# A change to a kernel

A Trainium2 kernel in raw Bass. Each change is traced through the code before it is run; then its result is given, and at the end why.

## The inputs

From the reference program:

~~~python
kernel_name = 'mk_cond_seq_d2_seqx_r2_c563f6'
~~~

The reference program's inputs, by name, type and shape:

~~~text
x: float32 [8, 512, 512]
cond_2048: float32 [8, 1024]
mask_BxSx1_fk1: float32 [8, 512, 1]
mask_BxS_ff1: float32 [8, 512]
L0_cond_ln_w: float32 [512]
L0_cond_ln_b: float32 [512]
L0_cond_Wq: float32 [512, 512]
L0_cond_bq: float32 [512]
L0_cond_Wk: float32 [512, 512]
L0_cond_bk: float32 [512]
L0_cond_Wv: float32 [512, 512]
L0_cond_bv: float32 [512]
L0_cond_W_emb: float32 [1024, 1024]
L0_cond_b_emb: float32 [1024]
L0_cond_ln2_w: float32 [512]
L0_cond_ln2_b: float32 [512]
L0_cond_W_out: float32 [512, 512]
L0_cond_b_out: float32 [512]
L1_cond_norm_w: float32 [512]
L1_cond_norm_b: float32 [512]
L1_cond_q_w: float32 [512, 512]
L1_cond_q_b: float32 [512]
L1_cond_k_w: float32 [512, 512]
L1_cond_k_b: float32 [512]
L1_cond_v_w: float32 [512, 512]
L1_cond_v_b: float32 [512]
L1_cond_emb_w: float32 [1024, 1024]
L1_cond_emb_b: float32 [1024]
L1_cond_sb_norm_w: float32 [512]
L1_cond_sb_norm_b: float32 [512]
L1_cond_out_w: float32 [512, 512]
L1_cond_out_b: float32 [512]
~~~

## The kernel

This version passes the check below. Parts that the changes do not touch are left out, as marked.

~~~python
from contextlib import ExitStack
import concourse.bass as bass
from concourse import mybir
ALU = mybir.AluOpType
ACT = mybir.ActivationFunctionType
AX = mybir.AxisListType
F32 = mybir.dt.float32
FR = mybir.dt.float32r
B, T, D, TE = 8, 512, 512, 1024
NT = T // 128
NC = D // 128
EPS = 1e-5
NEG = 1000000.0
H0, H1 = 8, 16
NG = 4
RM, RX, RE = 96, 98, 100
ADD = (("dve",) * 4, ("pool",) * 4, ("pool", "dve", "pool", "dve"))
class Counter:
    def __init__(self, handle):
        self.h, self.n = handle, 0
    def add(self, k):
        self.n += k
        return (self, self.n)
class Queues:
    def __init__(self, nc, ctx):
        self.nc, self.ctx, self.sems = nc, ctx, {}
        self.q = {e: [] for e in ("pe", "act", "dve", "pool", "sp")}
        self.seen = {e: {} for e in self.q}
    def sem(self, name):
        if name not in self.sems:
            self.sems[name] = Counter(self.ctx.enter_context(self.nc.semaphore("s_" + name)))
        return self.sems[name]
    def put(self, eng, fn, waits=(), sig=None):
        need = []
        for w in flat(waits):
            if self.seen[eng].get(w[0], 0) < w[1]:
                self.seen[eng][w[0]] = w[1]
                need.append(w)
        s = self.sem(sig) if sig else None
        step = 16 if eng == "sp" else 1
        self.q[eng].append((fn, need, s, step))
        return s.add(step) if s else None
    def run(self, eng, e):
        for fn, need, s, step in self.q[eng]:
            for c, v in need:
                e.wait_ge(c.h, v)
            ins = fn(e)
            if s:
                ins.then_inc(s.h, step)
def flat(ws):
    for w in ws:
        if w is None:
            continue
        if isinstance(w, tuple):
            yield w
        else:
            yield from flat(w)
def raw32(ap):
    return ap.bitcast(F32) if ap.dtype == FR else ap
class Ring:
    def __init__(self, bufs):
        self.bufs = bufs
        self.free = [(i, []) for i in range(len(bufs))]
    def take(self):
        assert self.free, "taken again before its readers were queued"
        i, w = self.free.pop(0)
        return i, self.bufs[i], w
    def release(self, i, *ticks):
        self.free.append((i, list(ticks)))
def interleave(*gens):
    live = [[g, (b - a) / total, a] for g, total, a, b in gens if g is not None]
    while live:
        it = min(live, key=lambda x: x[2])
        try:
            it[2] += next(it[0]) * it[1]
        except StopIteration:
            live.remove(it)
def chain(*gens):
    for g in gens:
        if g is not None:
            yield from g
def cond_two_layers(nc, A, out):
    ctx = ExitStack()
    with ctx:
        Q = Queues(nc, ctx)
        put = Q.put
        def sb(name, shape, dt=F32, c=ctx):
            return c.enter_context(nc.sbuf_tensor(name, shape, dt))
        md = nc.dram_tensor("mask_scratch", [2, B, T], F32, kind="Internal").ap()
        qkd = nc.dram_tensor("stack_scratch", [2, 2, 2, 128, T], F32, kind="Internal").ap()
        x1d = nc.dram_tensor("x1_scratch", [B, T, D], F32, kind="Internal").ap()
# ... lines 92 to 96 left out
        yb = sb("yb", [128, NT, D])
        sTh = sb("sTh", [128, NC, T], FR)
        sTl = sb("sTl", [128, NC, T], FR)
        tb = sb("tb", [128, D])
        ub = sb("ub", [128, D])
        vt = Ring([sb("vt0", [128, D]), sb("vt1", [128, D])])
        wr = Ring([sb(f"wr{i}", [128, D]) for i in range(4)])
# ... lines 104 to 107 left out
        mhalf = sb("mhalf", [128, NT])
        cols = sb("cols", [128, 24])
# ... lines 110 to 112 left out
        mod = sb("mod", [128, 2, NC, B])
# ... lines 114 to 118 left out
        ve = sb("ve", [128, 2, NT])
        rs = sb("rs", [128, 2, NT])
        nm = sb("nm", [128, 2, NT])
        c0 = ExitStack()
        mB = Ring([sb("mB0", [128, T], c=c0)])
        ET = sb("ET", [128, NC, T], c=c0)
# ... lines 125 to 128 left out
        eq = sb("eq", [128, NT, D], c=c0)
# ... lines 130 to 141 left out
        yrc = sb("yrc", [128, 4], c=c0)
        c0.close()
        c1 = ctx
        Qs = [sb(f"Qs{i}", [128, 4, T], FR, c=c1) for i in range(2)]
        Ks = [sb(f"Ks{i}", [128, 4, T], FR, c=c1) for i in range(2)]
# ... lines 147 to 154 left out
        ps = [ctx.enter_context(nc.psum_tensor(f"ps{i}", [128, 512], F32)) for i in range(8)]
        work = Ring([ps[0], ps[1]])
        aux = Ring([ps[2], ps[3], ps[4]])
        aux2 = Ring([ps[5], ps[6], ps[7]])
        sbank = Ring([ps[2], ps[3]])
        tbank = Ring([ps[4], ps[5]])
        PV, DEN = ps[6], ps[7]
        t_c = put("pool", lambda e: e.memset(ones[:], 1.0), sig="ones")
        t_c0 = put("pool", lambda e: e.memset(ident[:], 0.0), sig="const")
        t_id = put("pool", lambda e: e.affine_select(out=ident[:], in_=ident[:], compare_op=ALU.not_equal,
                                                     fill=1.0, base=0, pattern=[[-1, 128]],
                                                     channel_multiplier=1), [t_c0], sig="const")
        t_mh = put("pool", lambda e: e.memset(mhalf[:], -0.5), sig="const")
        def load(name, dst, src, waits=()):
            dst, src = raw32(dst), raw32(src)
            return put("sp", lambda e: e.dma_start(dst, src), waits, sig=name)
        t_mk = load("l_mk", mk[:], A["mk"])
        t_cT = load("l_cT", cT[:], A["cT"])
        t = put("act", lambda e: e.activation(cS[:], cT[:], ACT.Tanh, scale=0.5), [t_cT], "c_tanh")
        t2 = put("dve", lambda e: e.tensor_scalar(cU[:], cT[:], 0.5, None, ALU.mult), [t_cT], "c_half")
        t_cS = put("dve", lambda e: e.scalar_tensor_tensor(out=cS[:], in0=cS[:], scalar=1.0, in1=cU[:],
                                                           op0=ALU.add, op1=ALU.mult), [t, t2], "c_silu")
        state = {"mod": [], "lnb": [], "cols": [], "bv": [], "bo": [], "bq": [], "bk": [], "w": {},
                 "lnb_use": []}
        wfree = {n: [] for n in "qkvo"}
        yfree = {"yb": [], "sT": [], "t": [], "s": []}
        stored = {}
        def prep_cols(L):
            t = load(f"l_cols{L}", cols[:, 0:16], A[f"cols{L}"], [state["cols"]])
            i, lb, lw = vt.take()
            for c in range(NC):
                tl = put("dve", lambda e, c=c: e.tensor_scalar(lb[:, c * 128:(c + 1) * 128], ident[:], 0.0,
                                                               cols[:, 4 + c:5 + c], ALU.mult, ALU.add),
                         [t, t_id, lw], "lnb_b")
            state["cols_in"], state["lnb_in"] = t, tl
            state["lnb"] = [i, lb]
            state["cols"], state["lnb_use"] = [tl], []
        def prep_cols_end():
            vt.release(state["lnb"][0], *state["lnb_use"])
        def prep_w(L, n, bk=None):
            bk = bk or work
            fold = n != "o"
            i, bank, bw = bk.take() if fold else (None, None, [])
            for kt_ in range(NC):
                j, raw, rw = wr.take()
                tr = load(f"l_w{j}", raw[:], A[f"W{n}{L}"][kt_ * 128:(kt_ + 1) * 128, :], rw)
                sc = cols[:, kt_:kt_ + 1] if fold else 1.0
                hi, lo = Wh[n][:, kt_, :], Wl[n][:, kt_, :]
                th = put("act", lambda e, a=hi, r=raw, s=sc: e.activation(a, r[:], ACT.Identity, scale=s),
                         [tr, state["cols_in"], wfree[n]], f"w_hi")
                tl = put("dve", lambda e, a=lo, h=hi, r=raw, s=sc: e.scalar_tensor_tensor(
                    out=a, in0=r[:], scalar=s, in1=h.bitcast(F32), op0=ALU.mult, op1=ALU.subtract),
                    [tr, th, state["cols_in"], wfree[n]], "w_lo")
                if fold:
                    tm = put("pe", lambda e, k=kt_, r=raw, b_=bank, lb=state["lnb"][1]: e.matmul(
                        b_[:], lb[:, k * 128:(k + 1) * 128], r[:], start=(k == 0), stop=(k == NC - 1)),
                        [tr, state["lnb_in"], bw], "w_bias")
                    wr.release(j, th, tl, tm)
                else:
                    wr.release(j, th, tl)
                yield 1.0
            wfree[n] = []
            state["w"][n] = [th, tl]
            state["cols"] += [th, tl]
            if not fold:
                tb_ = load(f"l_bo", boB[:], A[f"bo{L}"].partition_broadcast(128), [state["bo"]])
                state["bo_in"], state["bo"] = tb_, []
                return
            state["lnb_use"] += [tm]
            dst = bvB if n == "v" else bqB
            if n == "v" or (n == "q" and L == 0):
                tb_ = load(f"l_b{n}", dst[:], A[f"b{n}{L}"].partition_broadcast(128), [state["b" + n]])
                ta = put("dve", lambda e, d=dst, b_=bank: e.tensor_tensor(d[:], b_[:], d[:], ALU.add),
                         [tb_, tm], "b_row")
                bk.release(i, ta)
                state["b" + n + "_in"], state["b" + n] = ta, []
            else:
                col = bqc if n == "q" else bkc
                j, raw, rw = wr.take()
                tb_ = load(f"l_w{j}", raw[:], A[f"b{n}{L}"].partition_broadcast(128), rw)
                ta = put("dve", lambda e, r=raw, b_=bank: e.tensor_tensor(r[:], b_[:], r[:], ALU.add),
                         [tb_, tm], "b_row")
                bk.release(i, ta)
                for c in range(NC):
                    td = put("dve", lambda e, r=raw, c=c: e.tensor_tensor(
                        r[:, c * 128:(c + 1) * 128], r[:, c * 128:(c + 1) * 128], ident[:], ALU.mult),
                        [ta, t_id], "b_diag")
                tc = put("dve", lambda e, r=raw, k=col: e.tensor_reduce(
                    k[:], r[:].rearrange("p (c n) -> p c n", c=NC), AX.X, ALU.add),
                    [td, state["b" + n]], "b_col")
                wr.release(j, tc)
                state["b" + n + "_in"], state["b" + n] = tc, []
            yield 1.0
        def prep_mod(L, bk=None):
            bk = bk or work
            for half in range(2):
                i, bank, bw = bk.take()
                for k in range(8):
                    j, raw, rw = wr.take()
                    tr = load(f"l_w{j}", raw[:], A[f"We{L}"][k * 128:(k + 1) * 128, half * 512:(half + 1) * 512], rw)
                    tm = put("pe", lambda e, k=k, r=raw, b_=bank: e.matmul(
                        b_[0:B, :], cS[:, k, :], r[:], start=(k == 0), stop=(k == 7)), [tr, t_cS, bw], "e_mm")
                    wr.release(j, tm)
                    yield 0.9
                j, raw, rw = wr.take()
                tb_ = load(f"l_w{j}", raw[0:B, :], A[f"be{L}"][half * 512:(half + 1) * 512].partition_broadcast(B), rw)
                ta = put("dve", lambda e, r=raw, b_=bank: e.tensor_tensor(r[0:B, :], b_[0:B, :], r[0:B, :], ALU.add),
                         [tb_, tm], "e_row")
                bk.release(i, ta)
                i, bank, bw = bk.take()
                for c in range(NC):
                    tt = put("pe", lambda e, c=c, r=raw, b_=bank: e.transpose(
                        b_[:, c * B:(c + 1) * B], r[0:B, c * 128:(c + 1) * 128], ident[0:B, 0:B]),
                        [ta, t_id, bw], "e_tr")
                wr.release(j, tt)
                src = bank[:, 0:NC * B].rearrange("p (c b) -> p c b", c=NC)
                if half == 0:
                    t1 = put("dve", lambda e, s=src: e.tensor_scalar(mod[:, 0], s, 1.0, 0.5, ALU.add, ALU.mult),
                             [tt, state["mod"]], "e_mod")
                    bk.release(i, t1)
                else:
                    for c in range(NC):
                        t2 = put("dve", lambda e, c=c, s=src: e.tensor_scalar(
                            mod[:, 1, c, :], s[:, c, :], 0.5, None, ALU.mult), [tt, state["mod"]], "e_mod")
                    bk.release(i, t2)
                    for c in range(NC):
                        t3 = put("dve", lambda e, c=c: e.scalar_tensor_tensor(
                            out=mod[:, 1, c, :], in0=mod[:, 0, c, :], scalar=cols[:, 12 + c:13 + c],
                            in1=mod[:, 1, c, :], op0=ALU.mult, op1=ALU.add), [t1, t2, state["cols_in"]], "e_mod")
                    for c in range(NC):
                        t3 = put("dve", lambda e, c=c: e.tensor_scalar(
                            mod[:, 0, c, :], mod[:, 0, c, :], cols[:, 8 + c:9 + c], None, ALU.mult),
                            [t3, state["cols_in"]], "e_mod")
                    state["mod_in"], state["mod"] = t3, []
                    state["cols"] += [t3]
                yield 0.9
        lnpar = [0]
        lnfree = {0: [], 1: []}
        def norm(src, dst, tin, nm_, res):
            p = lnpar[0] % 2
            lnpar[0] += 1
            for t in range(NT):
                ta = put("dve", lambda e, t=t: e.bn_stats(st[:, p, t, :], src[:, t, :]), [tin[t]], "ln_st")
                yield 0.4
                tg = put("dve", lambda e, t=t: e.bn_aggr(mv[:, p, t, :], st[:, p, t, :]), [ta, lnfree[p]], "ln_mv")
            tv = put("dve", lambda e: e.tensor_scalar(ve[:, p, :], mv[:, p, :, 1], EPS, None, ALU.add), [tg], "ln_ve")
            tn = put("dve", lambda e: e.tensor_scalar(nm[:, p, :], mv[:, p, :, 0], -1.0, None, ALU.mult), [tg], "ln_nm")
            tr = put("pool", lambda e: e.tensor_tensor(rs[:, p, :], ve[:, p, :], mhalf[:], ALU.pow), [tv, t_mh], "ln_rs")
            tn = put("pool", lambda e: e.tensor_tensor(nm[:, p, :], nm[:, p, :], rs[:, p, :], ALU.mult), [tn, tr], "ln_nr")
            yield 0.2
            for t in range(NT):
                res.append(put("pool", lambda e, t=t: e.tensor_scalar(
                    dst[:, t, :], src[:, t, :], rs[:, p, t:t + 1], nm[:, p, t:t + 1], ALU.mult, ALU.add),
                    [tn], nm_))
                yield 0.3
            lnfree[p] = [res[-1]]
        def turn(bank, srcs, waits, name):
            for t, s in enumerate(srcs):
                r = put("pe", lambda e, t=t, s=s: e.transpose(bank[:, t * 128:(t + 1) * 128], s, ident[:]),
                        [waits, t_id], name)
            return r
        def product(bank, lh, ll, rh, rl, waits, name, kw=None):
            for k in range(NC):
# ... lines 318 to 322 left out
                yield r
        xs = {"free": [], "T": None}
        def xbuf(L, b):
            return xin if L == 0 or b % 2 == 0 else vf
        def load_x(L, b, waits):
            src = A["x"] if L == 0 else x1d
            xs["in", L, b] = load(f"l_x{b % 2}", xbuf(L, b)[:],
                                  src[b].rearrange("(t p) d -> p t d", p=128), waits)
        def norm_x(L, b):
            buf = xbuf(L, b)
            xs["n", L, b] = []
            yield from norm(buf, buf, [xs["in", L, b]] * NT, "xn", xs["n", L, b])
        def turn_x(L, b):
            buf = xbuf(L, b)
            xt = []
            for c in range(NC):
                i, bank, bw = work.take()
                tt = turn(bank, [buf[:, t, c * 128:(c + 1) * 128] for t in range(NT)], [xs["n", L, b], bw], "xn_tr")
                th = put("act", lambda e, c=c, b_=bank: e.copy(xTh[:, c, :], b_[:]), [tt, xs["free"]], "xT_hi")
                yield 0.3
                tl = put("dve", lambda e, c=c, b_=bank: e.tensor_tensor(
                    xTl[:, c, :], b_[:], xTh[:, c, :].bitcast(F32), ALU.subtract), [tt, th, xs["free"]], "xT_lo")
                work.release(i, th, tl)
                xt.append([th, tl])
                yield 0.5
            xs["turned", L, b] = [tt]
            xs["T"] = xt
            if L == 0 and b + 1 < B:
                load_x(0, b + 1, [tt])
        def channel_major(n, g):
            return (lambda k: Wh[n][:, k, g * 128:(g + 1) * 128], lambda k: Wl[n][:, k, g * 128:(g + 1) * 128],
                    lambda k: xTh[:, k, :], lambda k: xTl[:, k, :])
        def token_major(n, t):
            return (lambda k: xTh[:, k, t * 128:(t + 1) * 128], lambda k: xTl[:, k, t * 128:(t + 1) * 128],
                    lambda k: Wh[n][:, k, :], lambda k: Wl[n][:, k, :])
        ys = {}
        def norm_y(L, b, ty):
            ys["n"] = []
            yield from norm(yb, yb, ty, "yn", ys["n"])
        def add_bo(t):
            j, xt, tx = ys["x", t]
            ys["x", t] = (j, xt, put("pool", lambda e: e.tensor_tensor(xt[:], xt[:], boB[:], ALU.add),
                                     [tx, state["bo_in"]], "xb"))
        def silu_y(L, b):
            bk = aux2 if L == 0 else work
            ys["T"] = []
            xsrc = A["x"] if L == 0 else x1d
            for t in range(NT):
                j, xt, xw = wr.take()
                ys["x", t] = (j, xt, load(f"l_w{j}", xt[:], xsrc[b, t * 128:(t + 1) * 128, :], xw))
            for c in range(NC):
                i, bank, bw = bk.take()
                tt = turn(bank, [yb[:, t, c * 128:(c + 1) * 128] for t in range(NT)], [ys["n"], bw], "yn_tr")
                ta = put("act", lambda e, c=c, b_=bank: e.activation(
                    tb[:], b_[:], ACT.Tanh, scale=mod[:, 0, c, b:b + 1], bias=mod[:, 1, c, b:b + 1]),
                    [tt, state["mod_in"], yfree["t"]], "y_tanh")
                yield 0.3
                tu = put("dve", lambda e, c=c, b_=bank: e.tensor_scalar(
                    ub[:], b_[:], mod[:, 0, c, b:b + 1], mod[:, 1, c, b:b + 1], ALU.mult, ALU.add),
                    [tt, ta, state["mod_in"], yfree["s"]], "y_u")
                bk.release(i, ta, tu)
                tsf = put("dve", lambda e: e.scalar_tensor_tensor(out=ub[:], in0=tb[:], scalar=1.0, in1=ub[:],
                                                                 op0=ALU.add, op1=ALU.mult), [ta, tu], "y_s")
                yfree["t"] = [tsf]
                yield 0.3
                tsh = put("act", lambda e, c=c: e.copy(sTh[:, c, :], ub[:]),
                          [tsf, yfree["sT"]], "s_hi")
                tsl = put("pool", lambda e, c=c: e.tensor_tensor(sTl[:, c, :], ub[:], sTh[:, c, :].bitcast(F32),
                                                                 ALU.subtract), [tsf, tsh, yfree["sT"]], "s_lo")
                yfree["s"] = [tsl]
                ys["T"].append([tsh, tsl])
                yield 0.2
                if L == 1:
                    add_bo(c)
            yfree["yb"] = [tt]
            state["mod"] = [ta, tu]
        def out_y(L, b, tiles):
            bk = aux2 if L == 0 else work
            for t in tiles:
                if L == 0:
                    add_bo(t)
                j, xt, tx = ys["x", t]
                i, bank, bw = bk.take()
                for tm in product(bank, lambda k, t=t: sTh[:, k, t * 128:(t + 1) * 128],
                                  lambda k, t=t: sTl[:, k, t * 128:(t + 1) * 128],
                                  lambda k: Wh["o"][:, k, :], lambda k: Wl["o"][:, k, :],
                                  [state["w"]["o"], bw], "o_mm", ys["T"]):
                    yield 0.65
                to = put("dve", lambda e, x=xt, b_=bank: e.tensor_tensor(x[:], b_[:], x[:], ALU.add), [tm, tx], "o_add")
                bk.release(i, to)
                dst = x1d if L == 0 else out
                tst = load(f"st{j}", dst[b, t * 128:(t + 1) * 128, :], xt[:], [to])
                wr.release(j, tst)
                stored.setdefault((L, b), []).append(tst)
            state["bo"] = [tx]
            yfree["sT"] = [tm]
            wfree["o"] = [tm]
        f0 = {"ET": [], "E": [], "v": [], "eq": [], "A": [], "qs": {0: [], 1: []}, "ks": {0: [], 1: []}}
# ... lines 421 to 425 left out
        def load_m0(b):
            im, mrow_, mw = mB.take()
            r0["m", b] = (im, mrow_, load("l_mB", mrow_[:], A["m0"][b].partition_broadcast(128), mw))
# ... lines 429 to 516 left out
        def state0(b):
# ... lines 518 to 547 left out
            f0["Aw"] = [tl2]
        def y0(b):
            held = None
            for g in range(NC + 1):
                nxt = None
                if g < NC:
                    i, bank, bw = aux.take()
                    tt = turn(bank, [eq[:, t, g * 128:(g + 1) * 128] for t in range(NT)], [r0["eq", b], bw], "q_tr")
                    jh, ah, wh_ = qh.take()
                    jl, al, wl_ = ql.take()
                    th = put("act", lambda e, a=ah, b_=bank: e.copy(a[:], b_[:]), [tt, wh_], "qT_hi")
                    yield 0.3
                    tl = put("dve", lambda e, a=al, h=ah, b_=bank: e.tensor_tensor(
                        a[:], b_[:], h[:].bitcast(F32), ALU.subtract), [tt, th, wl_], "qT_lo")
                    aux.release(i, th, tl)
                    nxt = (g, jh, ah, jl, al, th, tl)
                    yield 0.5
                if held is not None:
                    hg, jh, ah, jl, al, th, tl = held
                    for half in range(2):
                        i, bank, bw = aux2.take()
                        def f(e, half=half, g=hg, b_=bank, ah=ah, al=al):
                            for u in range(2):
                                t = 2 * half + u
                                n, o = slice(t * 128, (t + 1) * 128), b_[:, u * 130:(u + 1) * 130]
                                e.matmul(o, ah[:, n], Ah[:, g, :], start=True, stop=False)
                                e.matmul(o, ah[:, n], Al[:, g, :], start=False, stop=False)
                                r = e.matmul(o, al[:, n], Ah[:, g, :], start=False, stop=True)
                            return r
                        tm = put("pe", f, [th, tl, r0["A", b], bw], "y_mm")
                        y3 = bank[:, 0:260].rearrange("p (u n) -> p u n", u=2)
                        tr = put("dve", lambda e, y3=y3: e.reciprocal(
                            yrc[:].rearrange("p (u h) -> p u h", u=2), y3[:, :, 128:130]),
                            [tm, f0.get("yrc", [])], "y_rc")
                        o4 = yb[:, 2 * half:2 * half + 2, hg * 128:(hg + 1) * 128]
                        ty = put("dve", lambda e, o4=o4, y3=y3: e.tensor_tensor(
                            o4.rearrange("p u (h d) -> p u h d", h=2),
                            y3[:, :, 0:128].rearrange("p u (h d) -> p u h d", h=2),
                            yrc[:].rearrange("p (u h) -> p u h", u=2).unsqueeze(3).to_broadcast([128, 2, 2, 64]),
                            ALU.mult), [tr, yfree["yb"]], "y_sc")
                        aux2.release(i, ty)
                        f0["yrc"] = [ty]
                        yield 0.45
                    qh.release(jh, tm)
                    ql.release(jl, tm)
                held = nxt
            f0["eq"] = [tt]
            f0["A"] = [tm]
            r0["y", b] = [ty] * NT
        s1 = {"stack": {0: [], 1: []}, "qsg": [], "ksg": [], "v": [], "Ps": [], "yT": [], "dT": [], "nx": {0: [], 1: []},
              "mr": [], "rd": [], "nxd": [], "pv": [], "den": []}
        r1 = {}
        mf = {}
        def begin1(after):
            im, mt_, mw = vt.take()
            mrow, mrh, mrl = mt_[0:B, :], sg["q"][0:B, 0, :], sg["q"][0:B, 1, :]
            tm_ = load("l_mr", mrow, A["m1"], mw)
            t1 = put("dve", lambda e: e.tensor_scalar(mrow, mrow, 1.0, NEG, ALU.subtract, ALU.mult), [tm_], "mr")
            t2 = put("act", lambda e: e.copy(mrh, mrow), [t1, after], "mr_hi")
            t3 = put("dve", lambda e: e.tensor_tensor(mrl, mrow, mrh.bitcast(F32), ALU.subtract),
                     [t1, t2, after], "mr_lo")
            mf["m"] = [load("l_mrs0", md[0], mrh, [t2]), load("l_mrs1", md[1], mrl, [t3])]
            s1["qsg"] = mf["m"]
            vt.release(im, t2, t3)
            for i in range(2):
                ta = put("dve", lambda e, i=i: e.memset(Qs[i][RM:RM + 32].bitcast(F32), 1.0), after, "st_set")
                tb_ = put("dve", lambda e, i=i: e.memset(Ks[i][RM:RM + 32].bitcast(F32), 1.0), after, "st_set")
                s1["stack"][i] = [ta, tb_]
            mf["after"] = after
        def v1(b, tiles=range(NT)):
            for t in tiles:
                i, bank, bw = work.take()
                for tm in product(bank, *token_major("v", t), [state["w"]["v"], bw], "v_mm", xs["T"]):
                    yield 0.65
                j, vb, vw = vt.take()
                ta = put("dve", lambda e, v=vb, b_=bank: e.tensor_tensor(v[:], b_[:], bvB[:], ALU.add),
                         [tm, state["bv_in"], vw], "v_add")
                work.release(i, ta)
                yield 0.2
                tv = put("act", lambda e, v=vb, t=t: e.activation(
                    xbuf(1, b)[:, t, :], v[:], ACT.Identity, scale=mk[:, b, t:t + 1]),
                    [ta, t_mk1, xs["turned", 1, b], mf["after"]], "v_out")
                vt.release(j, tv)
            wfree["v"] = [tm]
            r1["v", b] = [tv]
        def qk1(b, g):
            par = (4 * b + g) % 2
            for n in "qk":
                col = bqc if n == "q" else bkc
                i, bank, bw = work.take()
                for tm in product(bank, *channel_major(n, g), [state["w"][n], bw], n + "_mm", xs["T"]):
                    yield 0.65
                hi, lo = sg[n][:, 0, :], sg[n][:, 1, :]
                th = put("act", lambda e, a=hi, b_=bank, c=col: e.activation(
                    a, b_[:], ACT.Identity, bias=c[:, g:g + 1]),
                    [tm, s1[n + "sg"], mf["after"], state["b" + n + "_in"]], n + "_hi")
                yield 0.3
                tl = put("dve", lambda e, a=lo, h=hi, b_=bank, c=col: e.scalar_tensor_tensor(
                    out=a, in0=b_[:], scalar=c[:, g:g + 1], in1=h.bitcast(F32),
                    op0=ALU.add, op1=ALU.subtract), [tm, th, s1[n + "sg"], mf["after"]], n + "_lo")
                work.release(i, th, tl)
                ts = load(f"stq_{n}{par}", qkd[par, "qk".index(n)].rearrange("s p n -> p s n"), sg[n][:],
                          [th, tl, r1.get(("ld", n, par))])
                s1[n + "sg"] = [ts]
                r1[n, b, g] = ts
            if g == NG - 1:
                xs["free"] = [tm]
        def stack1(b, g):
            par = (4 * b + g) % 2
            free = [s1["stack"][par], mf["after"]]
            r1["stack", b, g] = []
            for n, S, rows in (("q", Qs[par], (0, 0, 1)), ("k", Ks[par], (0, 1, 0))):
                for r, p in enumerate(rows):
                    td = load(f"stk{n}{par}", S[32 * r:32 * r + 32, :, :],
                              qkd[par, "qk".index(n), p].rearrange("(j r) n -> r j n", r=32),
                              [r1[n, b, g], free])
                r1["ld", n, par] = [td]
                r1["stack", b, g].append(td)
            if g < 2:
                td = load(f"stm{par}", Ks[par][RM:RM + 2, :, :],
                          md[:, b, :].unsqueeze(1).to_broadcast([2, 4, T]), [mf["m"], free])
                r1["stack", b, g].append(td)
        def max1(b, g):
            par = (4 * b + g) % 2
            for j in range(4):
                for t in range(NT):
                    i, bank, bw = sbank.take()
                    tm = put("pe", lambda e, j=j, t=t, b_=bank: e.matmul(
                        b_[:], Qs[par][0:RX, j, t * 128:(t + 1) * 128], Ks[par][0:RX, j, :], start=True, stop=True),
                        [r1["stack", b, g], bw], "S")
                    tx = put("dve", lambda e, j=j, t=t, b_=bank: e.tensor_reduce(
                        nx[:, par, j * NT + t:j * NT + t + 1], b_[:], AX.X, ALU.max, negate=True),
                        [tm, s1["nx"][par], mf["after"]], "S_max")
                    sbank.release(i, tx)
                    yield 0.216
            yield 0.3
            i, bank, bw = sbank.take()
            tt = put("pe", lambda e, b_=bank: e.transpose(b_[0:16, 0:128], nx[:, par, :], ident[:]), [tx, bw], "nx_tr")
            th = put("act", lambda e, b_=bank: e.copy(nxh[:], b_[0:16, 0:128]), [tt, s1["nxd"]], "nx_hi")
            yield 0.1
            tl = put("dve", lambda e, b_=bank: e.tensor_tensor(
                nxl[:], b_[0:16, 0:128], nxh[:].bitcast(F32), ALU.subtract),
                [tt, th, s1["nxd"]], "nx_lo")
            sbank.release(i, th, tl)
            s1["nx"][par] = [tt]
            for r, src in ((RX, nxh), (RX + 1, nxl)):
                td = load(f"nxd{par}", Qs[par][r:r + 1, :, :].rearrange("p j (t n) -> p (j t) n", t=NT),
                          src[:], [th, tl, tm])
            s1["nxd"] = [td]
            r1["nx", b, g] = [td]
        def att1(b, g, after_st):
            par = (4 * b + g) % 2
            prev = None
            def pv(m, pb, te):
                def f(e, m=m, pb=pb):
                    for j in range(4):
                        h = 4 * g + j
                        r = e.matmul(PV[32 * j:32 * j + 32, :], xbuf(1, b)[:, m, h * 32:(h + 1) * 32], pb[:, j, :],
                                     start=(m == 0), stop=(m == NT - 1))
                    return r
                return put("pe", f, [te, r1["v", b], s1["pv"]], "PV")
            def add(j, m, acc, pb, pte, tk):
                eng = ADD[m - 1][j]
                return put(eng, lambda e: e.tensor_tensor(acc[:, j, :], acc[:, j, :], pb[:, j, :], ALU.add),
                           [pte[j], tk[j]], f"Ps_{eng}")
            tk = None
            for m in range(NT + 1):
                if m < NT:
                    ip, pb, pw = Pb.take()
                    te = []
                    for j in range(4):
                        i, bank, bw = tbank.take()
                        tm = put("pe", lambda e, j=j, m=m, b_=bank: e.matmul(
                            b_[:], Ks[par][0:RE, j, m * 128:(m + 1) * 128], Qs[par][0:RE, j, :], start=True, stop=True),
                            [r1["nx", b, g], bw], "ST")
                        te.append(put("act", lambda e, j=j, b_=bank, pb=pb: e.activation(
                            pb[:, j, :], b_[:], ACT.Exp), [tm, pw, mf["after"]], "P"))
                        tbank.release(i, te[-1])
                        yield 0.216
                        if m >= 2:
                            tk[j] = add(j, m - 1, pk, prev[2], prev[3], tk)
                    if m == NT - 1:
                        s1["stack"][par] = [tm]
                        if after_st is not None:
                            after_st()
                if prev is not None:
                    pm, pip, ppb, pte = prev
                    tpv = pv(pm, ppb, pte)
                    yield 1.1
                    if pm == 0:
                        ik, pk, tk = pip, ppb, [tpv] * 4
                    elif m < NT:
                        Pb.release(pip, tpv, *tk)
                if m < NT:
                    prev = (m, ip, pb, te)
            for j in range(4):
                tk[j] = add(j, NT - 1, pk, ppb, pte, tk)
            Pb.release(pip, tpv, *tk)
            iy, yT, yw = vt.take()
            tcy = put("act", lambda e: e.copy(yT[:], PV[:]), [tpv, yw], "yT")
            if g == NG - 1 and b + 2 < B:
                load_x(1, b + 2, [tpv, stored[0, b + 2]])
            r1["tail", b, g] = (iy, yT, tcy, tk, ik, pk)
        def tail1(b, g):
            iy, yT, tcy, tps, ik, pk = r1["tail", b, g]
            yield 0.2
            ta = turn(PV, [yT[:, t * 128:(t + 1) * 128] for t in range(NT)], [tcy], "y1_tr")
            vt.release(iy, ta)
            yield 0.1
            ty = put("act", lambda e: e.copy(yb[:, :, g * 128:(g + 1) * 128],
                                             PV[:].rearrange("p (t n) -> p t n", t=NT)), [ta, yfree["yb"]], "y1")
            s1["pv"] = [ty]
            yield 0.9
            def f(e):
                for j in range(4):
                    r = e.matmul(DEN[32 * j:32 * j + 32, :], sel[:, 4 - g:36 - g], pk[:, j, :],
                                 start=(g == 0), stop=(g == NG - 1))
                return r
            td = put("pe", f, [tps, s1["den"], t_sel], "den")
            Pb.release(ik, td)
            yield 1.1
            if g == NG - 1:
                idt, dT, dw = vt.take()
                tcd = put("act", lambda e: e.copy(dT[:], DEN[:]), [td, dw], "dT")
                yield 1.0
                tb_ = turn(DEN, [dT[:, t * 128:(t + 1) * 128] for t in range(NT)], [tcd], "d1_tr")
                vt.release(idt, tb_)
                tr = put("dve", lambda e: e.reciprocal(
                    rd[:].rearrange("p t g j -> p t j g"),
                    DEN[:].rearrange("p (t j l) -> p t j l", t=NT, j=4)[:, :, :, 0:4]),
                    [tb_, s1["rd"], mf["after"]], "rd")
                s1["den"] = [tr]
                ys_ = []
                for t in range(NT):
                    ys_.append(put("dve", lambda e, t=t: e.tensor_tensor(
                        yb[:, t, :].rearrange("p (h l) -> p h l", h=H1),
                        yb[:, t, :].rearrange("p (h l) -> p h l", h=H1),
                        rd[:, t, :, :].rearrange("p g j -> p (g j)").unsqueeze(2).to_broadcast([128, H1, 32]),
                        ALU.mult), [ty, tr], "y1_sc"))
                s1["rd"] = [ys_[-1]]
                yield 0.8
                yield from norm_y(1, b, ys_)
        def run(*gs):
            for _ in chain(*gs):
                pass
        load_x(0, 0, [])
        load_m0(0)
        prep_cols(0)
        interleave((chain(prep_w(0, "k"), turn_x(0, 0)), 8.2, 0, 1), (norm_x(0, 0), 3.0, 0, 0.3))
        mask_m0(0)
        for b in range(B):
            past, first = b >= 1, b == 0
            interleave((k0(b), 10.4, 0, 1), (y0(b - 1) if past else None, 6.8, 0.05, 1),
                       (norm_x(0, b + 1) if b + 1 < B else None, 3.0, 0.3, 0.9),
                       (chain(prep_w(0, "v", aux2), prep_w(0, "q", aux2)) if first else None, 10.0, 0.2, 1))
            if first:
                prep_cols_end()
            interleave((v0(b), 11.6, 0, 1), (turn_e0(b), 3.2, 0.1, 0.8),
                       (norm_y(0, b - 1, r0["y", b - 1]) if past else None, 3.0, 0, 0.8),
                       (prep_w(0, "o", aux2) if first else None, 4.0, 0, 1))
            interleave((q0(b), 11.6, 0, 1), (state0(b), 2.6, 0.35, 1),
                       (silu_y(0, b - 1) if past else None, 3.2, 0, 0.75),
                       (prep_mod(0, aux2) if first else None, 16.2, 0, 1))
            interleave((out_y(0, b - 1, range(NT)) if past else None, 10.4, 0.05, 1),
                       (turn_x(0, b + 1) if b + 1 < B else None, 3.2, 0, 0.9))
        t_mk1 = load("l_mk1", mk[:], A["mk1"], [r0["v", B - 1]])
        load_x(1, 0, [stored[0, 0], xs["turned", 0, B - 1]])
        prep_cols(1)
        interleave((chain(prep_w(1, "q"), prep_w(1, "k"), prep_w(1, "v")), 15.0, 0, 1), (y0(B - 1), 6.8, 0, 0.6),
                   (norm_x(1, 0), 3.0, 0.1, 0.5))
        prep_cols_end()
        after = list(flat([f0["A"], f0["E"], f0["v"], f0["eq"], f0["ET"], f0["yrc"], f0["ks"][0], f0["ks"][1],
                           r0["krc", B - 1], f0["Aw"], state["bq"], state["bk"]]))
        t_sel = put("pool", lambda e: e.memset(sel[:], 0.0), after, "sel")
        t_sel = put("pool", lambda e: e.memset(sel[:, 4:5], 1.0), [t_sel], "sel")
        begin1(after)
        load_x(1, 1, [stored[0, 1], after])
        interleave((chain(turn_x(1, 0), qk1(0, 0)), 9.0, 0, 1),
                   (chain(norm_y(0, B - 1, r0["y", B - 1]), silu_y(0, B - 1)), 6.2, 0, 1))
        stack1(0, 0)
        interleave((chain(v1(0), qk1(0, 1)), 15.6, 0, 1), (out_y(0, B - 1, range(NT)), 10.4, 0.2, 1))
        stack1(0, 1)
        last_psum = [w for r in (aux, aux2) for _, w in r.free]
        for r in (sbank, tbank):
            r.free = [(i, last_psum) for i in range(2)]
        s1["pv"], s1["den"] = list(last_psum), list(last_psum)
        run(max1(0, 0))
        seq = [(b, g) for b in range(B) for g in range(NG)]
        for n, (b, g) in enumerate(seq):
            nx1 = seq[n + 1] if n + 1 < len(seq) else None
            nx2 = seq[n + 2] if n + 2 < len(seq) else None
            fill, cost = [], 0.1
            if nx2:
                fill.append(qk1(*nx2))
                cost += 5.8
            if b == 0 and g < 2:
                fill += [prep_w(1, "o")] if g == 0 else [prep_mod(1)]
                cost += 4.0 if g == 0 else 16.2
            if g == 0 and b >= 1:
                fill += [silu_y(1, b - 1), out_y(1, b - 1, range(0, 1))]
                cost += 5.8
            if g == 1 and b + 1 < B:
                fill += [turn_x(1, b + 1)]
                cost += 3.2
            if g in (1, 2) and b >= 1:
                fill += [out_y(1, b - 1, range(1, 2) if g == 1 else range(2, NT))]
                cost += 2.6 * g
            if g in (2, 3) and b + 1 < B:
                fill += [v1(b + 1, range(0, 1) if g == 2 else range(1, NT))]
                cost += 2.6 if g == 2 else 7.8
            interleave((att1(b, g, (lambda: stack1(*nx2)) if nx2 else None), 7.8, 0.03, 1),
                       (tail1(*seq[n - 1]) if n else None, 2.3 if seq[n - 1][1] < NG - 1 else 7.1, 0, 0.3 if seq[n - 1][1] < NG - 1 else 0.4),
                       (norm_x(1, b + 1) if g == 0 and b + 1 < B else None, 3.0, 0.2, 0.9),
                       (max1(*nx1) if nx1 else None, 3.5, 0.1, 0.7),
                       (chain(*fill) if fill else None, cost, 0, min(1, 0.7 * cost / 5.8)))
        run(tail1(B - 1, NG - 1), silu_y(1, B - 1), out_y(1, B - 1, range(NT)))
        for j in range(4):
            c = Q.sem(f"st{j}")
            Q.q["sp"].append((lambda e: None, [(c, c.n)], None, 16))
        block = ctx.enter_context(nc.Block())
        @block.sync
        def _(e):
            Q.run("sp", e)
        @block.gpsimd
        def _(e):
            Q.run("pool", e)
        @block.scalar
        def _(e):
            Q.run("act", e)
        @block.vector
        def _(e):
            Q.run("dve", e)
        @block.tensor
        def _(e):
            Q.run("pe", e)
def kernel(**inputs):
# ... lines 884 to 888 left out
    def col(v):
        return v.reshape(NC, 128).T
    def mcol(m):
        return np.ascontiguousarray(m.reshape(B, NT, 128).transpose(2, 0, 1))
# ... lines 893 to 911 left out
    for n, v in a.items():
        v = np.ascontiguousarray(v)
        arrays["in_" + n] = v
        aps[n] = nc.dram_tensor("in_" + n, v.shape, mb.dt.from_np(v.dtype), kind="ExternalInput").ap()
    out = nc.dram_tensor("out_0", (B, T, D), mb.dt.float32, kind="ExternalOutput").ap()
# ... lines 917 to 920 left out
~~~

## The check

Each version is built for the chip and then run in the instruction-level simulator with its race detector on. The run must end, and the outputs must be finite and agree with the reference within bounds. A version can fail by a data race, a semaphore race, a deadlock, NaN or inf, wrong values, a read of memory that it has not written, or a refusal by the build. The simulator fills memory that was never written with NaN and refuses most reads of bytes that still belong to an earlier tile. The race detector takes semaphore waits and drains, with what follows from them, as order. Queue order serves between TensorE's matmuls and transposes, except in the row-tile case below; on another engine it does not order a compute instruction's write after an earlier compute instruction's read, whatever the distance. It also counts as data races, when nothing orders them, two engines on one PSUM bank and 32-partition quadrant, reads included; two matmuls from different row tiles of one tiling mode into one bank and quadrant; and two Pool instructions in which different Q7 cores both read or both write the same 16 partitions, the cores being counted from each operand's start partition. A wait on an engine's compute instruction covers its earlier compute instructions. Most reads of SBUF or PSUM bytes last written under another tensor's name are refused, padding included.

## Change 1, to the kernel above

~~~diff
--- before.py
+++ after.py
@@ -58,8 +58,8 @@
 def raw32(ap):
     return ap.bitcast(F32) if ap.dtype == FR else ap
 class Ring:
-    def __init__(self, bufs):
-        self.bufs = bufs
+    def __init__(self, bufs, name=""):
+        self.bufs, self.name = bufs, name
         self.free = [(i, []) for i in range(len(bufs))]
     def take(self):
         assert self.free, "taken again before its readers were queued"
@@ -174,7 +174,7 @@
         t2 = put("dve", lambda e: e.tensor_scalar(cU[:], cT[:], 0.5, None, ALU.mult), [t_cT], "c_half")
         t_cS = put("dve", lambda e: e.scalar_tensor_tensor(out=cS[:], in0=cS[:], scalar=1.0, in1=cU[:],
                                                            op0=ALU.add, op1=ALU.mult), [t, t2], "c_silu")
-        state = {"mod": [], "lnb": [], "cols": [], "bv": [], "bo": [], "bq": [], "bk": [], "w": {},
+        state = {"set": [], "mod": [], "lnb": [], "cols": [], "bv": [], "bo": [], "bq": [], "bk": [], "w": {},
                  "lnb_use": []}
         wfree = {n: [] for n in "qkvo"}
         yfree = {"yb": [], "sT": [], "t": [], "s": []}
@@ -191,13 +191,13 @@
             state["cols"], state["lnb_use"] = [tl], []
         def prep_cols_end():
             vt.release(state["lnb"][0], *state["lnb_use"])
-        def prep_w(L, n, bk=None):
-            bk = bk or work
+        def prep_w(L, n, bk=None, raws=None):
+            bk, raws = bk or work, raws or wr
             fold = n != "o"
             i, bank, bw = bk.take() if fold else (None, None, [])
             for kt_ in range(NC):
-                j, raw, rw = wr.take()
-                tr = load(f"l_w{j}", raw[:], A[f"W{n}{L}"][kt_ * 128:(kt_ + 1) * 128, :], rw)
+                j, raw, rw = raws.take()
+                tr = load(f"l_w{raws.name}{j}", raw[:], A[f"W{n}{L}"][kt_ * 128:(kt_ + 1) * 128, :], rw)
                 sc = cols[:, kt_:kt_ + 1] if fold else 1.0
                 hi, lo = Wh[n][:, kt_, :], Wl[n][:, kt_, :]
                 th = put("act", lambda e, a=hi, r=raw, s=sc: e.activation(a, r[:], ACT.Identity, scale=s),
@@ -209,9 +209,9 @@
                     tm = put("pe", lambda e, k=kt_, r=raw, b_=bank, lb=state["lnb"][1]: e.matmul(
                         b_[:], lb[:, k * 128:(k + 1) * 128], r[:], start=(k == 0), stop=(k == NC - 1)),
                         [tr, state["lnb_in"], bw], "w_bias")
-                    wr.release(j, th, tl, tm)
+                    raws.release(j, th, tl, tm)
                 else:
-                    wr.release(j, th, tl)
+                    raws.release(j, th, tl)
                 yield 1.0
             wfree[n] = []
             state["w"][n] = [th, tl]
@@ -245,9 +245,9 @@
                 wr.release(j, tc)
                 state["b" + n + "_in"], state["b" + n] = tc, []
             yield 1.0
-        def prep_mod(L, bk=None):
+        def prep_mod(L, bk=None, halves=range(2)):
             bk = bk or work
-            for half in range(2):
+            for half in halves:
                 i, bank, bw = bk.take()
                 for k in range(8):
                     j, raw, rw = wr.take()
@@ -272,6 +272,7 @@
                     t1 = put("dve", lambda e, s=src: e.tensor_scalar(mod[:, 0], s, 1.0, 0.5, ALU.add, ALU.mult),
                              [tt, state["mod"]], "e_mod")
                     bk.release(i, t1)
+                    state["mod_scale"] = t1
                 else:
                     for c in range(NC):
                         t2 = put("dve", lambda e, c=c, s=src: e.tensor_scalar(
@@ -280,7 +281,7 @@
                     for c in range(NC):
                         t3 = put("dve", lambda e, c=c: e.scalar_tensor_tensor(
                             out=mod[:, 1, c, :], in0=mod[:, 0, c, :], scalar=cols[:, 12 + c:13 + c],
-                            in1=mod[:, 1, c, :], op0=ALU.mult, op1=ALU.add), [t1, t2, state["cols_in"]], "e_mod")
+                            in1=mod[:, 1, c, :], op0=ALU.mult, op1=ALU.add), [state["mod_scale"], t2, state["cols_in"]], "e_mod")
                     for c in range(NC):
                         t3 = put("dve", lambda e, c=c: e.tensor_scalar(
                             mod[:, 0, c, :], mod[:, 0, c, :], cols[:, 8 + c:9 + c], None, ALU.mult),
@@ -290,7 +291,7 @@
                 yield 0.9
         lnpar = [0]
         lnfree = {0: [], 1: []}
-        def norm(src, dst, tin, nm_, res):
+        def norm(L, src, dst, tin, nm_, res):
             p = lnpar[0] % 2
             lnpar[0] += 1
             for t in range(NT):
@@ -299,13 +300,19 @@
                 tg = put("dve", lambda e, t=t: e.bn_aggr(mv[:, p, t, :], st[:, p, t, :]), [ta, lnfree[p]], "ln_mv")
             tv = put("dve", lambda e: e.tensor_scalar(ve[:, p, :], mv[:, p, :, 1], EPS, None, ALU.add), [tg], "ln_ve")
             tn = put("dve", lambda e: e.tensor_scalar(nm[:, p, :], mv[:, p, :, 0], -1.0, None, ALU.mult), [tg], "ln_nm")
-            tr = put("pool", lambda e: e.tensor_tensor(rs[:, p, :], ve[:, p, :], mhalf[:], ALU.pow), [tv, t_mh], "ln_rs")
+            tr = put("pool", lambda e: e.tensor_tensor(rs[:, p, :], ve[:, p, :], mhalf[:], ALU.pow), [tv, t_mh, state["set"]],
+                     "ln_rs")
             tn = put("pool", lambda e: e.tensor_tensor(nm[:, p, :], nm[:, p, :], rs[:, p, :], ALU.mult), [tn, tr], "ln_nr")
             yield 0.2
             for t in range(NT):
-                res.append(put("pool", lambda e, t=t: e.tensor_scalar(
-                    dst[:, t, :], src[:, t, :], rs[:, p, t:t + 1], nm[:, p, t:t + 1], ALU.mult, ALU.add),
-                    [tn], nm_))
+                if L == 0:
+                    res.append(put("pool", lambda e, t=t: e.tensor_scalar(
+                        dst[:, t, :], src[:, t, :], rs[:, p, t:t + 1], nm[:, p, t:t + 1], ALU.mult, ALU.add),
+                        [tn], nm_))
+                else:
+                    res.append(put("act", lambda e, t=t: e.activation(
+                        dst[:, t, :], src[:, t, :], ACT.Identity, scale=rs[:, p, t:t + 1], bias=nm[:, p, t:t + 1]),
+                        [tn], nm_))
                 yield 0.3
             lnfree[p] = [res[-1]]
         def turn(bank, srcs, waits, name):
@@ -331,7 +338,7 @@
         def norm_x(L, b):
             buf = xbuf(L, b)
             xs["n", L, b] = []
-            yield from norm(buf, buf, [xs["in", L, b]] * NT, "xn", xs["n", L, b])
+            yield from norm(L, buf, buf, [xs["in", L, b]] * NT, "xn", xs["n", L, b])
         def turn_x(L, b):
             buf = xbuf(L, b)
             xt = []
@@ -358,7 +365,7 @@
         ys = {}
         def norm_y(L, b, ty):
             ys["n"] = []
-            yield from norm(yb, yb, ty, "yn", ys["n"])
+            yield from norm(L, yb, yb, ty, "yn", ys["n"])
         def add_bo(t):
             j, xt, tx = ys["x", t]
             ys["x", t] = (j, xt, put("pool", lambda e: e.tensor_tensor(xt[:], xt[:], boB[:], ALU.add),
@@ -384,11 +391,12 @@
                 tsf = put("dve", lambda e: e.scalar_tensor_tensor(out=ub[:], in0=tb[:], scalar=1.0, in1=ub[:],
                                                                  op0=ALU.add, op1=ALU.mult), [ta, tu], "y_s")
                 yfree["t"] = [tsf]
-                yield 0.3
+                yield 0.2
                 tsh = put("act", lambda e, c=c: e.copy(sTh[:, c, :], ub[:]),
                           [tsf, yfree["sT"]], "s_hi")
-                tsl = put("pool", lambda e, c=c: e.tensor_tensor(sTl[:, c, :], ub[:], sTh[:, c, :].bitcast(F32),
-                                                                 ALU.subtract), [tsf, tsh, yfree["sT"]], "s_lo")
+                yield 0.1
+                tsl = put("dve" if L == 0 else "pool", lambda e, c=c: e.tensor_tensor(sTl[:, c, :], ub[:], sTh[:, c, :].bitcast(F32),
+                                                                 ALU.subtract), [tsf, tsh, yfree["sT"]], f"s_lo{L}")
                 yfree["s"] = [tsl]
                 ys["T"].append([tsh, tsl])
                 yield 0.2
@@ -609,10 +617,13 @@
             mf["m"] = [load("l_mrs0", md[0], mrh, [t2]), load("l_mrs1", md[1], mrl, [t3])]
             s1["qsg"] = mf["m"]
             vt.release(im, t2, t3)
+            prev = t_sel
             for i in range(2):
-                ta = put("dve", lambda e, i=i: e.memset(Qs[i][RM:RM + 32].bitcast(F32), 1.0), after, "st_set")
-                tb_ = put("dve", lambda e, i=i: e.memset(Ks[i][RM:RM + 32].bitcast(F32), 1.0), after, "st_set")
+                ta = put("pool", lambda e, i=i: e.memset(Qs[i][RM:RM + 32].bitcast(F32), 1.0), [after, prev], "st_set")
+                tb_ = prev = put("pool", lambda e, i=i: e.memset(Ks[i][RM:RM + 32].bitcast(F32), 1.0),
+                                 [after, ta], "st_set")
                 s1["stack"][i] = [ta, tb_]
+            state["set"] = [tb_]
             mf["after"] = after
         def v1(b, tiles=range(NT)):
             for t in tiles:
@@ -784,12 +795,18 @@
                         yb[:, t, :].rearrange("p (h l) -> p h l", h=H1),
                         rd[:, t, :, :].rearrange("p g j -> p (g j)").unsqueeze(2).to_broadcast([128, H1, 32]),
                         ALU.mult), [ty, tr], "y1_sc"))
+                    yield 0.4
                 s1["rd"] = [ys_[-1]]
-                yield 0.8
                 yield from norm_y(1, b, ys_)
         def run(*gs):
             for _ in chain(*gs):
                 pass
+        spare = Ring([ET[:, c, :] for c in range(NC)], "x")
+        def first_w1():
+            load_x(1, 0, [stored[0, 0], xs["turned", 0, B - 1]])
+            spare.free = [(i, f0["ET"]) for i, _ in spare.free]
+            prep_cols(1)
+            yield from chain(prep_w(1, "q", None, spare), prep_w(1, "k", None, spare))
         load_x(0, 0, [])
         load_m0(0)
         prep_cols(0)
@@ -809,14 +826,12 @@
                        (silu_y(0, b - 1) if past else None, 3.2, 0, 0.75),
                        (prep_mod(0, aux2) if first else None, 16.2, 0, 1))
             interleave((out_y(0, b - 1, range(NT)) if past else None, 10.4, 0.05, 1),
-                       (turn_x(0, b + 1) if b + 1 < B else None, 3.2, 0, 0.9))
+                       (turn_x(0, b + 1) if b + 1 < B else first_w1(), 3.2 if b + 1 < B else 10.0, 0, 0.9),
+                       (norm_x(1, 0) if b + 1 == B else None, 3.0, 0.4, 1))
         t_mk1 = load("l_mk1", mk[:], A["mk1"], [r0["v", B - 1]])
-        load_x(1, 0, [stored[0, 0], xs["turned", 0, B - 1]])
-        prep_cols(1)
-        interleave((chain(prep_w(1, "q"), prep_w(1, "k"), prep_w(1, "v")), 15.0, 0, 1), (y0(B - 1), 6.8, 0, 0.6),
-                   (norm_x(1, 0), 3.0, 0.1, 0.5))
+        interleave((prep_w(1, "v", None, spare), 5.0, 0, 0.9), (y0(B - 1), 6.8, 0, 1))
         prep_cols_end()
-        after = list(flat([f0["A"], f0["E"], f0["v"], f0["eq"], f0["ET"], f0["yrc"], f0["ks"][0], f0["ks"][1],
+        after = list(flat([[w for _, w in spare.free], f0["A"], f0["E"], f0["v"], f0["eq"], f0["ET"], f0["yrc"], f0["ks"][0], f0["ks"][1],
                            r0["krc", B - 1], f0["Aw"], state["bq"], state["bk"]]))
         t_sel = put("pool", lambda e: e.memset(sel[:], 0.0), after, "sel")
         t_sel = put("pool", lambda e: e.memset(sel[:, 4:5], 1.0), [t_sel], "sel")
@@ -840,23 +855,23 @@
             if nx2:
                 fill.append(qk1(*nx2))
                 cost += 5.8
-            if b == 0 and g < 2:
-                fill += [prep_w(1, "o")] if g == 0 else [prep_mod(1)]
-                cost += 4.0 if g == 0 else 16.2
+            if b == 0 and g < 3:
+                fill += [prep_w(1, "o") if g == 0 else prep_mod(1, None, [g - 1])]
+                cost += 4.0 if g == 0 else 8.1
             if g == 0 and b >= 1:
-                fill += [silu_y(1, b - 1), out_y(1, b - 1, range(0, 1))]
-                cost += 5.8
+                fill += [silu_y(1, b - 1)]
+                cost += 3.2
             if g == 1 and b + 1 < B:
                 fill += [turn_x(1, b + 1)]
                 cost += 3.2
             if g in (1, 2) and b >= 1:
-                fill += [out_y(1, b - 1, range(1, 2) if g == 1 else range(2, NT))]
-                cost += 2.6 * g
+                fill += [out_y(1, b - 1, range(2 * g - 2, 2 * g))]
+                cost += 5.2
             if g in (2, 3) and b + 1 < B:
                 fill += [v1(b + 1, range(0, 1) if g == 2 else range(1, NT))]
                 cost += 2.6 if g == 2 else 7.8
             interleave((att1(b, g, (lambda: stack1(*nx2)) if nx2 else None), 7.8, 0.03, 1),
-                       (tail1(*seq[n - 1]) if n else None, 2.3 if seq[n - 1][1] < NG - 1 else 7.1, 0, 0.3 if seq[n - 1][1] < NG - 1 else 0.4),
+                       (tail1(*seq[n - 1]) if n else None, 2.3 if seq[n - 1][1] < NG - 1 else 7.9, 0, 0.3 if seq[n - 1][1] < NG - 1 else 0.4),
                        (norm_x(1, b + 1) if g == 0 and b + 1 < B else None, 3.0, 0.2, 0.9),
                        (max1(*nx1) if nx1 else None, 3.5, 0.1, 0.7),
                        (chain(*fill) if fill else None, cost, 0, min(1, 0.7 * cost / 5.8)))
~~~

### Trace

1. The diff, in order:
   - `Ring` gains `name` (default `""`).
   - `state` gains `"set"`.
   - `prep_w` gains `raws`: slot source and semaphore `l_w{raws.name}{j}`.
   - `prep_mod` gains `halves`, and `state["mod_scale"]` replaces `t1` in half 1.
   - `norm` gains `L`: layer 1 applies scale and bias on ACT, and `ln_rs` waits on `state["set"]`.
   - `silu_y`: yields are split, and the layer 0 `sTl` write moves to DVE, semaphore `s_lo{L}`.
   - `begin1`: four memsets of rows 96-127 of Qs/Ks move from DVE to Pool, chained.
   - `tail1`: the yield 0.8 becomes 0.4 after each of four scalings.
   - `spare` (four ET slices) and `first_w1` are new. Layer 1's q and k weights and `norm_x(1, 0)` move into the last layer 0 phase; v runs beside `y0(B - 1)`.
   - `after` gains the spare readers.
   - Layer 1 fill: `prep_mod` halves go to g=1 and g=2, `out_y` tiles 0-1 to g=1 and 2-3 to g=2. The `tail1` cost becomes 7.9.

2. Naming and slots of `spare`. `ET[:, c, :]` is [128, 512] F32, the shape of a `wr` buffer. `raws or wr` picks the ring given, since `Ring` defines no length. The semaphores are `l_wx0` to `l_wx3`, distinct from `l_w0` to `l_w3`. Each `prep_w` takes slots 0, 1, 2, 3 and releases each with `th, tl, tm` before its yield. The k load into slot 0 waits on q's three readers, all of which waited on q's DMA, so no two DMAs are in flight on one semaphore.

3. Is ET still in use when the first load lands? `spare.free = [(i, f0["ET"]) ...]` runs inside the generator body, at its first step, after the interleave holding `state0(B - 1)` is exhausted. `f0["ET"]` is therefore the final list. `y0(B - 1)` reads `eq`, `ah`, `al`, `Ah`, `Al`, and not ET. The lines filling `f0["ET"]` are left out; the printed name and its use in `after` are consistent with a reader list.

4. ET shares bytes with c1 tensors. Could a c1 write reach them early? `after` includes `[w for _, w in spare.free]`, taken when v's four slots have been released with their ACT, DVE and PE readers; these follow q's and k's readers through the slot waits. The printed c1 writers in `begin1`, `stack1`, `qk1` and `att1` wait on `after` or on `mf["after"]`. ET is read only as ET, after its own DMA.

5. Does `wr` run dry? In that phase `silu_y(0, 6)` has taken all four slots for residual tiles, and the q bias path calls `wr.take()`.
   - `first_w1` advances 0.9/10 = 0.09 per unit. After four yields of 1.0 it resumes at 0.36 and takes a slot.
   - `out_y` advances 0.95/10.4 = 0.0913 per unit from 0.05. Taking four yields a tile (cost 10.4 = 16 × 0.65; `product` is partly left out), tile 0 resumes at 0.05 + 2.6 × 0.0913 = 0.2875 and calls `wr.release(j, tst)`.
   - 0.2875 is below 0.36, so a slot is free when q asks.
   - The k bias comes at 9 × 0.09 = 0.81, with three tiles released. The v bias uses `bvB`, not `wr`.
   
   The assertion does not fire. `work` loses at most one bank, and `out_y` uses `aux2`.

6. Does `norm_x(1, 0)` find `xs["in", 1, 0]`? `first_w1` starts at 0 and calls `load_x` at once; `norm_x` starts at 0.4. The load waits on `xs["turned", 0, 7]`, set one trip earlier, so `xin` is no longer being read.

7. ACT normalisation. `activation` with [128, 1] SBUF scale and bias is legal. ACT waits only on `tn`, a Pool tick that follows `tr`, `tv`, `tg` and the input load; this orders both scalars and the DVE reads of `src` before the in-place write. For reuse of `rs[:, p]`, the next `bn_aggr` waits on `lnfree[p]`, now the ACT tick, and `tv` then `ln_rs` follow it. The ACT read is covered.

8. Semaphores `xn` and `yn` now have two incrementing engines. Can a layer 0 wait be met by an ACT increment? Pool makes `xn` 1 to 32 in layer 0. ACT's first increment, to 33, waits on an `ln_nr` queued on Pool behind those 32, and a wait on an engine's compute instruction covers its earlier compute instructions. For `yn`, `norm_y(0, 7)` is queued on Pool well before the `ln_nr` of `norm_y(1, 0)`. Every increment has one order.

9. Pool memsets start at partition 96, so their Q7 cores differ from those of 128-partition Pool operations on the same partitions. The Trainium skill's GPSIMD engine page states that consecutive Pool instructions are no barrier between the cores, so waits are needed on both sides.
   - Before: `prev = t_sel`, so the first memset waits on the last `sel` write, which covers all earlier Pool work.
   - Between: ticks 1, 2, 3, 4 of `st_set`, each waiting on its predecessor.
   - After: the next Pool instruction queued is `ln_rs` of `norm_y(0, 7)`, because `turn_x` and `qk1` put nothing on Pool. It waits on `state["set"]`, tick 4; Pool had seen only 3, so the wait is emitted, and later Pool work sits behind it.
   
   `stack1` waits on `s1["stack"]`, so DMA writes to rows 96-97 follow the memsets.

10. `s_lo0` on DVE: `tsl` waits on `tsf`, `tsh` and `yfree["sT"]`. The next `y_u` waits on `yfree["s"]`, which covers the reads of `ub` by DVE and, through `tsh`, by ACT. Both SBUF inputs start at partition 0. The new yield falls inside a single live `silu_y`, so `ub` is not contested.

11. `prep_mod` halves: g=1 writes `mod[:, 0]` after the users in `state["mod"]`; g=2 reads `state["mod_scale"]` and sets `mod_in`. The first layer 1 `silu_y` comes at b=1, g=0, later. Layer 0's default runs halves 0 and 1 as before.

12. Does `silu_y(1, b - 1)` see the full `ys["n"]`? At g=0 the fill costs 0.1 + 5.8 + 3.2 = 9.1 over 1.0, so `silu_y` starts at 5.8/9.1 = 0.64. `tail1` sums to 0.2 + 0.1 + 0.9 + 1.1 + 1.0 + 1.6 + 3.0 = 7.9 and ends at 0.4, with all four ticks in the list.

13. `out_y` over two phases: tiles 0-1 at g=1, 2-3 at g=2; all four `wr` slots return before the next `silu_y` at g=0. `yfree["sT"]` ends on tile 3's matmul. `silu_y` sets `yfree["yb"]` during g=0, before the `tail1` of g=1 writes `yb`. At b=0 `prep_w` and `prep_mod` use `wr` after `out_y(0, 7)` has released it.

14. Deadlock: printed waits name ticks of instructions already queued, so list order satisfies every queue.

15. Weighing. No printed line leaves an access open. The riskiest new access is the DMA into ET slices, closed by `f0["ET"]` on entry and by the spare readers in `after` on exit; next come the Pool memsets, closed by `prev = t_sel` and `state["set"]`. The remaining doubt is the unseen filling of `f0["ET"]`. The forecast is a pass.

Verdict before the run: it passes the check (chance of passing: 86 in 100).

### Result

The version passed the check.

## Why change 1 passed

A near version failed with a data race:

~~~text
RaceCondition: Serialization hazard (Pool instruction with Q7 core 6 writing SBUF partitions 96-111 then Pool instruction with Q7 core 0 writing SBUF partitions 96-111): the earlier instruction is Pool instruction #163 and engine Pool is only synchronized with Pool instructions through #162 when the current instruction issues; two Q7 cores both reading, or both writing, the same 16 SBUF partitions at the same time can corrupt data and hang the Pool engine (seen on trn2 hardware). Make the Pool engine wait for the earlier instruction's completion before it issues the current one.
Earlier instruction:
[cut]
~~~

From that version to this one:

~~~diff
--- before.py
+++ after.py
@@ -175,5 +175,5 @@
         t_cS = put("dve", lambda e: e.scalar_tensor_tensor(out=cS[:], in0=cS[:], scalar=1.0, in1=cU[:],
                                                            op0=ALU.add, op1=ALU.mult), [t, t2], "c_silu")
-        state = {"mod": [], "lnb": [], "cols": [], "bv": [], "bo": [], "bq": [], "bk": [], "w": {},
+        state = {"set": [], "mod": [], "lnb": [], "cols": [], "bv": [], "bo": [], "bq": [], "bk": [], "w": {},
                  "lnb_use": []}
         wfree = {n: [] for n in "qkvo"}
@@ -301,5 +301,6 @@
             tv = put("dve", lambda e: e.tensor_scalar(ve[:, p, :], mv[:, p, :, 1], EPS, None, ALU.add), [tg], "ln_ve")
             tn = put("dve", lambda e: e.tensor_scalar(nm[:, p, :], mv[:, p, :, 0], -1.0, None, ALU.mult), [tg], "ln_nm")
-            tr = put("pool", lambda e: e.tensor_tensor(rs[:, p, :], ve[:, p, :], mhalf[:], ALU.pow), [tv, t_mh], "ln_rs")
+            tr = put("pool", lambda e: e.tensor_tensor(rs[:, p, :], ve[:, p, :], mhalf[:], ALU.pow), [tv, t_mh, state["set"]],
+                     "ln_rs")
             tn = put("pool", lambda e: e.tensor_tensor(nm[:, p, :], nm[:, p, :], rs[:, p, :], ALU.mult), [tn, tr], "ln_nr")
             yield 0.2
@@ -617,8 +618,11 @@
             s1["qsg"] = mf["m"]
             vt.release(im, t2, t3)
+            prev = t_sel
             for i in range(2):
-                ta = put("pool", lambda e, i=i: e.memset(Qs[i][RM:RM + 32].bitcast(F32), 1.0), after, "st_set")
-                tb_ = put("pool", lambda e, i=i: e.memset(Ks[i][RM:RM + 32].bitcast(F32), 1.0), after, "st_set")
+                ta = put("pool", lambda e, i=i: e.memset(Qs[i][RM:RM + 32].bitcast(F32), 1.0), [after, prev], "st_set")
+                tb_ = prev = put("pool", lambda e, i=i: e.memset(Ks[i][RM:RM + 32].bitcast(F32), 1.0),
+                                 [after, ta], "st_set")
                 s1["stack"][i] = [ta, tb_]
+            state["set"] = [tb_]
             mf["after"] = after
         def v1(b, tiles=range(NT)):
~~~

The place most easily broken is the move of the four `memset` calls on `Qs[i][RM:RM + 32]` and `Ks[i][RM:RM + 32]` from DVE to Pool. Their operand starts at partition 96. Pool's Q7 cores are counted from that start, so core 0 writes partitions 96-111. In a Pool instruction whose output starts at partition 0 and spans 128 partitions, core 6 writes them.

The near version queued these memsets with `after` alone. Its message names core 6 writing 96-111, then core 0 writing 96-111, with Pool synchronized only through #162 while the earlier instruction is #163. The pair is likely the second `sel` memset followed by the first `Qs` memset, since `after` was collected before `t_sel` existed; the cut message does not print the instructions.

`prev = t_sel` with `[after, prev]` makes Pool wait for that write. `[after, ta]` and the carried `prev` chain the four memsets. On the far side, `state["set"] = [tb_]` makes the next `ln_rs`, an operation from partition 0, wait for the last memset. That side guards the reverse pairing, which the printed part of the message does not show.

The deciding rule, that two cores must not both write the same 16 partitions unordered, comes from the message. In the earlier passing kernel these memsets were on DVE, so they brought in no second Pool core mapping.

On a chip. No chip run of this version is shown, and a pass in the simulator leaves that open.

The trace in hindsight. Step 9 decided it: it found the start-96 core mapping and all three waits (before, between, after). Its support was the page's stale-read warning; the rule that applies here is the message's write-write one, to the same effect.

Step 14 is too wide: "printed waits name ticks of instructions already queued" is right for what is printed, yet left-out generators also queue work. Step 3 rests on the unseen filling of `f0["ET"]`, and step 5's four yields a tile on `product`, partly left out. The pass settles for the simulator the doubt about `f0["ET"]`, the `wr` assertion and the deadlock question. Recounted, 0.36 against 0.2875, 5.8/9.1 = 0.64 and the sum 7.9 hold.

To carry over. When work moves to Pool with an operand that starts at a partition other than 0, check for a wait both against the Pool instruction queued before it and against the one queued after it, because the same partitions then belong to different Q7 cores.
